# A change to a kernel

A Trainium2 kernel in raw Bass. Each change is traced through the code before it is run; then its result is given, and at the end why.

## The inputs

The reference program's inputs, by name, type and shape:

~~~text
x: float32 [1250, 768]
src: int32 [20000]
dst: int32 [20000]
L0_gnn_W1: float32 [1024, 768]
L0_gnn_att_src1: float32 [8, 128]
L0_gnn_att_dst1: float32 [8, 128]
L0_gnn_b1: float32 [1024]
L0_gnn_W2: float32 [768, 1024]
L0_gnn_att_src2: float32 [1, 768]
L0_gnn_att_dst2: float32 [1, 768]
L0_gnn_b2: float32 [768]
L0_mix_ln1_g: float32 [768]
L0_mix_ln1_b: float32 [768]
L0_mix_qkv_w: float32 [768, 2304]
L0_mix_qkv_b: float32 [2304]
L0_mix_w_orf: float32 [12, 64, 384]
L0_mix_proj_w: float32 [768, 768]
L0_mix_proj_b: float32 [768]
L0_mix_ln2_g: float32 [768]
L0_mix_ln2_b: float32 [768]
L0_mix_fc1_w: float32 [768, 3072]
L0_mix_fc1_b: float32 [3072]
L0_mix_fc2_w: float32 [3072, 768]
L0_mix_fc2_b: float32 [768]
L0_ffn_P: float32 [8, 768, 16]
L0_ffn_C: float32 [8, 64, 16]
L0_ffn_W1: float32 [8, 64, 16, 32]
L0_ffn_b1: float32 [8, 64, 32]
L0_ffn_W2: float32 [8, 64, 32, 16]
L0_ffn_b2: float32 [8, 64, 16]
L0_ffn_G1: float32 [128, 256]
L0_ffn_g1b: float32 [256]
L0_ffn_G2: float32 [256, 768]
L0_ffn_g2b: float32 [768]
L1_gnn_W1: float32 [768, 768]
L1_gnn_a_src1: float32 [8, 96]
L1_gnn_a_dst1: float32 [8, 96]
L1_gnn_b1: float32 [768]
L1_gnn_W2: float32 [768, 768]
L1_gnn_a_src2: float32 [1, 768]
L1_gnn_a_dst2: float32 [1, 768]
L1_gnn_b2: float32 [768]
L1_mix_W_qkv: float32 [768, 2304]
L1_mix_W_proj: float32 [768, 768]
L1_mix_b_proj: float32 [768]
L1_mix_gamma: float32 [768]
L1_mix_beta: float32 [768]
L1_mix_random_features: float32 [256, 64]
L1_ffn_w_in: float32 [512, 768]
L1_ffn_g_in: float32 [768]
L1_ffn_w_out: float32 [768, 256]
L1_ffn_g_out: float32 [256]
~~~

## The kernel

This version passes the check below. Parts that the changes do not touch are left out, as marked.

~~~python
from contextlib import ExitStack, contextmanager
import numpy as np
import concourse.bass as bass
from concourse import mybir
F32 = mybir.dt.float32
BF16 = mybir.dt.bfloat16
F32R = mybir.dt.float32r
F16 = mybir.dt.float16
I32 = mybir.dt.int32
I16 = mybir.dt.int16
ACT = mybir.ActivationFunctionType
ALU = mybir.AluOpType
# ... lines 13 to 15 left out
D = 768
NT = 10
TP = N // NT
KB = D // 128
HEADS = 12
HD = D // HEADS
HP = HEADS // 2
CHUNKS = [(0, 512), (512, 512), (1024, N - 1024)]
# ... lines 24 to 29 left out
ES, ER, EM, EH = 8, 16, 64, 32
EJ = EM * EH // 128
NPART = [(0, 0), (1, 0), (0, 1), (1, 1), (2, 0), (0, 2)]
LOGGED = (1, 3, 5, 7)
PLAIN = tuple(t for t in range(NT) if t not in LOGGED)
EXTRA = 128
RELEASED, RELEASED_AT = {}, []
def new_semaphore(nc, name):
    num = min(nc.free_semaphores, key=lambda n: (RELEASED.get(n, -1), n))
    return nc.alloc_semaphore(name, num=num)
class Stage:
    def __init__(self, nc, name):
        self.nc, self.name, self.sems = nc, name, []
# ... lines 43 to 45 left out
    def sb(self, name, shape, dt=F32):
        return self.ctx.enter_context(self.nc.sbuf_tensor(f"{self.name}_{name}", shape, dt))
    def ps(self, name, shape, dt=F32):
        return self.ctx.enter_context(self.nc.psum_tensor(f"{self.name}_{name}", shape, dt))
    def sem(self, name):
        s = new_semaphore(self.nc, f"{self.name}_{name}")
        self.sems.append(s)
        return s
# ... lines 54 to 60 left out
class Chain:
    def __init__(self, eng, sem, base=0):
        self.eng, self.sem, self.base, self.n = eng, sem, base, 0
    def done(self, ins):
        self.n += 1
        return ins.then_inc(self.sem, 1)
    def wait(self):
        self.eng.wait_ge(self.sem, self.base + self.n)
# ... lines 69 to 71 left out
def tokens(ap2d):
    return ap2d.rearrange("(t p) d -> p t d", p=TP)
def move_rows(eng, to, of, sem):
    eng.dma_start(to[0:ROWS], of[0:ROWS]).then_inc(sem, 16)
    eng.dma_start(to[ROWS:TP], of[ROWS:TP]).then_inc(sem, 16)
# ... lines 77 to 84 left out
    for _ in range(n):
        pe.matmul(bank[:, 0:256].rearrange("p (a n) -> p a n", a=2), ident[:], ident[:].unsqueeze(1).to_broadcast([128, 2, 128]),
                  start=True, stop=True)
class Edges:
    COLS, SLOTS = 8, 2
    def __init__(self, nc, sb, keys_d, adj_flat):
        self.nc, self.keys_d, self.adj_flat = nc, keys_d, adj_flat
        self.chunks = EC // self.COLS
        self.zero = sb("edge_zero", [TP, N // 2])
        self.key = sb("edge_key", [TP, EC])
        self.keys = sb("edge_keys", [TP, self.SLOTS, self.COLS * TP])
        self.weight = sb("edge_weight", [TP, TP], BF16)
        self.spare = sb("edge_spare", [TP, 1])
        self.off, self.val = sb("edge_off", [TP, EC], I32), sb("edge_val", [TP, EC])
        self.cleared = new_semaphore(nc, "edge_cleared")
        self.keys_ld = [new_semaphore(nc, f"edge_keys_ld{u}") for u in range(self.SLOTS)]
        self.cleared_n = 0
# ... lines 102 to 115 left out
    def __init__(self, nc, name, sb):
        self.room = sb(f"{name}_room", [128, NT * D])
        self.x = self.room[0:TP, :].rearrange("p (t d) -> p t d", t=NT)
        self.stored, self.stored_n = new_semaphore(nc, f"{name}_stored"), 32 * (NT // 2)
class EdgeCounts:
    def __init__(self, S, edges):
        self.edges, cols = edges, edges.COLS
        self.keys, self.keys_ld = edges.keys, edges.keys_ld
        self.total = S.sb("total", [TP, 2, cols])
        self.offset = S.sb("offset", [TP, 2, cols])
        self.summed, self.placed, self.ready = S.sem("edge_summed"), S.sem("edge_placed"), S.sem("edge_ready")
        self.added = [S.sem("added0"), S.sem("added1")]
        S.sems.append(edges.cleared)
        S.sems.extend(edges.keys_ld)
    def load(self, sp, k, u):
        sp.wait_ge(self.summed, (k - self.edges.SLOTS + 1) * self.edges.COLS)
        self.edges.load_keys(sp, k, u)
    def count(self, dve, k, u, nth):
        edges, cols = self.edges, self.edges.COLS
        own = bass.ds(k * cols, cols)
# ... lines 136 to 182 left out
        x_ld, gains_ld, low_ld, loaded = [S.sem(f"x_ld{g}") for g in range(pairs)], S.sem("gains_ld"), S.sem("low_ld"), S.sem("loaded")
# ... lines 184 to 333 left out
    def __init__(self, nc, name, sb, w_d):
        self.w, self.w_d = sb(f"{name}_w", [128, 2, KB, 128]), w_d
        self.loaded = new_semaphore(nc, f"{name}_first_ld")
    def load(self, sp):
        for k, c in enumerate((0, D)):
            sp.dma_start(self.w[:, k], kblocks(self.w_d)[:, :, c:c + 128]).then_inc(self.loaded, 16)
def performer_stage(nc, name, ident, y_parts, first, w_d, bias_cols, vbias_d, feat_d, per_head, m, scale, eps, out_d, edges=None, late=None, scan=None):
    mb_n = m // 128
    per = 512 // m
# ... lines 343 to 353 left out
    with Stage(nc, name) as S:
# ... lines 355 to 380 left out
        w_ld, w_high, w_split, o_st = S.sem("w_ld"), S.sem("w_high"), S.sem("w_split"), S.sem("o_st")
# ... lines 382 to 396 left out
        with nc.Block(no_gpsimd_drain=True) as block:
# ... lines 398 to 419 left out
                def store(g):
                    sp.wait_ge(o_kept, g * 4 + 5)
                    move_rows(sp, tokens(out_d)[:, :, bass.ds(g * 128, 128)], o[:], o_st)
# ... lines 423 to 465 left out
                def values(i, split):
                    g = i * 2
                    pe.wait_ge(w_split, split)
                    if not isinstance(i, int):
                        pe.wait_ge(exp_done, g * units + 1)
                    for t in range(NT):
                        if t >= 4 and t % 2 == 0:
                            pe.wait_ge(lo_done, g * 6 + 3 + t // 2 - 1)
                        for kb in range(KB):
                            for n, (yp, wp) in enumerate(passes):
                                ins = pe.matmul(wide[0:TP, phi_banks[t // 2], t % 2 * 256:t % 2 * 256 + 256],
                                                y_parts[yp][:, kb, t * TP:(t + 1) * TP], v_parts[wp][:, :, kb, :],
                                                start=(kb == 0 and n == 0), stop=(kb == KB - 1 and n == 2))
                        if t % 2 == 1:
                            ins.then_inc(v_proj, 1)
# ... lines 481 to 640 left out
            def _(dve):
# ... lines 642 to 658 left out
                def keep_values(i, first_bank=0, end=NT // 2):
                    for b in range(first_bank, end):
                        dve.wait_ge(v_proj, i * 5 + b + 1)
                        got = wide[0:TP, phi_banks[b], :].rearrange("p (t x c) -> p t x c", t=2, x=4)
                        to = v[:, 2 * b:2 * b + 2, :, 0:HD]
# ... lines 664 to 800 left out
class Shifts:
    def __init__(self, S, ident, heads, a_s, a_d, mx, a_s08, a_s02, shift_d, tps):
        self.ident, self.heads, self.shift_d, self.tps = ident, heads, shift_d, tps
        self.cols = a_s, a_d, mx, a_s08, a_s02
        self.m = S.sb("m", [TP, heads, NT])
        self.shift = S.sb("shift", [TP, 2, heads, NT])
        self.rows = S.sb("shift_rows", [heads * NT, 2, TP])
        self.chain, self.ready = S.sem("shift_chain"), S.sem("shift_ready")
        self.turned, self.kept, self.stored = S.sem("shift_turned"), S.sem("shift_kept"), S.sem("shift_stored")
    def make(self, dve):
        a_s, a_d, mx, a_s08, a_s02 = self.cols
        m, shift = self.m, self.shift
        steps_done = Chain(dve, self.chain)
        steps_done.done(dve.tensor_tensor(mx[:], mx[:], a_d[:], ALU.add))
        steps_done.done(dve.tensor_scalar(a_s02[:], a_s[:], 0.2, None, ALU.mult))
        steps_done.done(dve.tensor_scalar(a_s08[:], a_s[:], 0.8, None, ALU.mult))
        steps_done.wait()
        steps_done.done(dve.scalar_tensor_tensor(out=m[:], in0=mx[:], scalar=0.2, in1=mx[:], op0=ALU.mult, op1=ALU.max))
        steps_done.wait()
        dve.tensor_tensor(shift[:, 0], a_d[:], m[:], ALU.subtract).then_inc(self.ready, 1)
        dve.scalar_tensor_tensor(out=shift[:, 1], in0=a_d[:], scalar=0.2, in1=m[:],
                                 op0=ALU.mult, op1=ALU.subtract).then_inc(self.ready, 1)
# ... lines 823 to 827 left out
    def keep(self, dve):
        for r in range(2):
            dve.wait_ge(self.turned, r + 1)
            dve.tensor_copy(self.rows[:, r, :], self.tps(r)[0:self.heads * NT, 0:TP]).then_inc(self.kept, 1)
    def store(self, sp):
        sp.wait_ge(self.kept, 2)
        sp.dma_start(self.shift_d[:, 0:self.heads * N].rearrange("r (a n) -> a r n", n=TP), self.rows[:]).then_inc(self.stored, 16)
class FirstShift:
    def __init__(self, nc, name, sh, shift_d):
        self.sh, self.shift_d = sh, shift_d
        self.loaded = [new_semaphore(nc, f"{name}_first_sh_ld{u}") for u in range(2)]
    def load(self, sp):
# ... lines 840 to 849 stand in the diff
    first_of = {t0: p for p, (t0, _) in enumerate(pieces)}
    half = D // 2
    turns = [("a", 0)]
# ... lines 853 to 857 left out
    with Stage(nc, name) as S:
# ... lines 859 to 875 left out
        split, full_ready = S.sem("split"), S.sem("full_ready")
        xn_ld, x_ld = ([S.sem(f"{s}{p}") for p in range(len(pieces))] for s in ("xn_ld", "x_ld"))
        a_ld = [S.sem(f"a_ld{t}") for t in range(NT)]
        w_ld, bias_ld = [S.sem(f"w_ld{kb}") for kb in range(KB)], S.sem("bias_ld")
        centred = S.sem("centred")
        w_high, w_split, a_high, a_split = (S.sem(s) for s in ("w_high", "w_split", "a_high", "a_split"))
        rows_ld, chain = S.sem("rows_ld"), S.sem("chain")
# ... lines 883 to 889 stand in the diff
        shifts = Shifts(S, ident, *shift_of, lambda r: tps[:, r, KB * 128:KB * 128 + 128]) if shift_of is not None else None
        with nc.Block(no_gpsimd_drain=True) as block:
            @block.sync
            def _(sp):
                def load_tiles(to, src_d, sem, p):
                    tiles = slice(*pieces[p])
                    move_rows(sp, to[:, tiles, :], tokens(src_d)[:, tiles, :], sem[p])
                def load_a(t):
                    move_rows(sp, a[:, t, :], attn_d[t * TP:(t + 1) * TP, :], a_ld[t])
                def load_w(kb):
                    sp.dma_start(w[:, kb, :], w_d[kb * 128:(kb + 1) * 128, :]).then_inc(w_ld[kb], 16)
# ... lines 901 to 916 left out
                if shifts is not None:
                    shifts.store(sp)
                load_tiles(h, xn_d, xn_ld, 1)
                sp.wait_ge(w_split, KB)
                load_tiles(x, x_d, x_ld, 1)
                for t in range(5, NT):
                    load_a(t)
                load_tiles(h, xn_d, xn_ld, 2)
                load_tiles(x, x_d, x_ld, 2)
# ... lines 926 to 933 stand in the diff
                        move_rows(sp, tokens(sum_d)[:, t - 1:t + 1, :], late.tiles[:], late.stored)
# ... lines 935 to 942 stand in the diff
                    n = nth[kind, t]
                    if kind == "y":
                        pe.wait_ge(normed, t + 1)
# ... lines 946 to 959 left out
                for t in range(NT):
# ... lines 961 to 965 left out
                    for kb in range(KB):
                        if t == 0:
                            pe.wait_ge(w_split, kb + 1)
# ... lines 969 to 982 left out
            def _(act):
# ... lines 984 to 990 left out
                def keep_a(t):
# ... lines 992 to 995 left out
                    act.copy(aT_hi[:, t % 2], turned_a(t)).then_inc(a_high, 1)
                def high_w(kb):
                    act.wait_ge(w_ld[kb], 16)
# ... lines 999 to 1029 left out
            def _(dve):
# ... lines 1031 to 1063 left out
                def total(t):
# ... lines 1065 to 1068 left out
                    else:
# ... lines 1070 to 1073 left out
                        to = late.tiles[:, t - NT + 2, :] if late is not None and t >= NT - 2 else x[:, t, :]
# ... lines 1075 to 1103 left out
def fc1_stage(nc, ident, yT, w_d, bias_cols, hidden, mask_d, rows_d, mx, next_cols, next_d, counts_d, logs_d):
# ... lines 1105 to 1109 left out
    with Stage(nc, "fc1") as S:
# ... lines 1111 to 1115 left out
        w_ld = [S.sem("w_ld0"), S.sem("w_ld1")]
        bias_ld, w_high, w_split, done, kept = (S.sem(s) for s in ("bias_ld", "w_high", "w_split", "done", "kept"))
        scan = MaxScan(S, mask_d, rows_d, 8, mx, room)
        next_st = S.sem("next_st")
        counts, log, absent = S.sb("counts", [TP, N], I16), S.sb("log", [TP, N]), S.sb("absent", [TP, N])
        counts_ld, at_least_one, absent_set, logged, log_ready, log_st = (S.sem(s) for s in (
            "counts_ld", "at_least_one", "absent_set", "logged", "log_ready", "log_st"))
        with nc.Block(no_gpsimd_drain=True) as block:
            @block.sync
            def _(sp):
                sp.dma_start(bias[:], bias_cols).then_inc(bias_ld, 16)
                def load(g, u):
                    sp.dma_start(w[:, u], kblocks(w_d)[:, :, bass.ds(g * 128, 128)]).then_inc(w_ld[u], 16)
# ... lines 1129 to 1230 left out
class LateSums:
    SLOTS = 4
    def __init__(self, nc, acc):
        self.acc = acc
        self.stored = [new_semaphore(nc, f"late_sums_st{u}") for u in range(self.SLOTS)]
    def wait(self, sp):
        for u in range(self.SLOTS):
            sp.wait_ge(self.stored[u], 32 * len(range(u, NT, self.SLOTS)))
def fc2_stage(nc, hidden, w_d, bias_d, more_bias_d, sum_d, ahead, ident, shift_of, first, late, expert_parts):
    groups = [(0, 4), (4, 3), (7, 3)]
    kb_n = 4 * KB
    steps = [(g, k) for g in range(len(groups)) for k in range(kb_n)]
    WR, HL, AS = 4, 3, LateSums.SLOTS
    wide, half = 4 * TP, D // 2
    with Stage(nc, "fc2") as S:
# ... lines 1246 to 1251 left out
        w_ld = [S.sem(f"w_ld{u}") for u in range(WR)]
        acc_ld = [S.sem(f"acc_ld{u}") for u in range(AS)]
        bias_ld, bias_ready, based, ahead_ld = (S.sem(s) for s in ("bias_ld", "bias_ready", "based", "ahead_ld"))
        w_high, w_split, x_high, x_split, step_done, o_done, summed = (S.sem(s) for s in (
# ... lines 1256 to 1263 left out
        def wait_step(eng, i):
            g, k = steps[i]
            if k == kb_n - 1:
                eng.wait_ge(o_done, sum(groups[g]))
            else:
                eng.wait_ge(step_done, g * (kb_n - 1) + k + 1)
        with nc.Block(no_gpsimd_drain=True) as block:
            @block.sync
            def _(sp):
                def load_acc(t):
                    if t >= AS:
                        sp.wait_ge(stored[t % AS], 32 * (t // AS))
                    move_rows(sp, acc[:, t % AS, :], sum_d[t * TP:(t + 1) * TP, :], acc_ld[t % AS])
                def store(t):
                    sp.wait_ge(summed, t + 1)
                    move_rows(sp, sum_d[t * TP:(t + 1) * TP, :], acc[:, t % AS, :], stored[t % AS])
                for i, (g, k) in enumerate(steps):
                    if i >= WR:
# ... lines 1282 to 1290 stand in the diff
                        move_rows(sp, more[:], row_bcast(more_bias_d, TP), bias_ld)
                    if i == kb_n + WR:
                        sp.wait_ge(x_split, kb_n)
                    if i >= kb_n + WR and i % 4 == 0 and i // 4 - KB - 1 < len(ahead):
                        move_rows(sp, *ahead[i // 4 - KB - 1], ahead_ld)
                    if i == 42:
                        shifts.store(sp)
# ... lines 1298 to 1300 left out
                    if k == 6 and g:
                        for t in range(sum(groups[g - 1]) - groups[g - 1][1], sum(groups[g - 1])):
                            store(t)
# ... lines 1304 to 1306 left out
                for t in range(groups[-1][0], NT):
                    store(t)
                sp.wait_ge(shifts.stored, 16)
                sp.wait_ge(ahead_ld, 32 * len(ahead))
# ... lines 1311 to 1317 stand in the diff
                for i, (g, k) in enumerate(steps):
                    t0, tn = groups[g]
                    u = i % HL
# ... lines 1321 to 1325 left out
                    pe.wait_ge(w_split, i + 1)
# ... lines 1327 to 1343 left out
            def _(act):
                for i, (g, k) in enumerate(steps):
# ... lines 1346 to 1349 left out
                    act.copy(x_hi[:, u, 0:tn * TP], rows_of(g, k)).then_inc(x_high, 1)
                    act.wait_ge(w_ld[i % WR], 16 * (i // WR + 1))
                    act.copy(w_hi[:, u, :], w[:, i % WR, :]).then_inc(w_high, 1)
# ... lines 1353 to 1389 left out
class Counts:
    SLOTS = 3
    def __init__(self, adj_d, mask_d, counts_d):
        self.adj_d, self.mask_d, self.counts_d = adj_d, mask_d, counts_d
def gat_project_stage(nc, name, ident, x_d, k, act_kind, bias_d, w_d, heads, width, asrc_d, adst_d, h, a_s, a_d, rows_d,
                      ahead=(), h_d=None, ternary=None, edges=None, first=None):
    kb_n = k // 128
# ... lines 1397 to 1399 left out
    hh = max(heads // 2, 1)
    with Stage(nc, name) as S:
# ... lines 1402 to 1414 left out
        ahead_ld, h_st = S.sem("ahead_ld"), S.sem("h_st")
        if h is None:
            h = S.sb("h", [TP, NT, heads, width + 1])
        w_ld, att_ld, bias_ld = [S.sem(f"w_ld{u}") for u in range(ws)], S.sem("att_ld"), S.sem("bias_ld")
        w_high, w_split, x_high = S.sem("w_high"), S.sem("w_split"), S.sem("x_high")
# ... lines 1420 to 1423 left out
        if edges is not None:
            slots = edges.SLOTS
            adj = S.sb("adj", [TP, slots, 2, N])
            mask = S.sb("mask", [TP, NT, N], BF16)
            counts = S.sb("counts", [TP, N], I16)
# ... lines 1429 to 1723 left out
class Ternary:
    def __init__(self, win_d, wout_d, rounded_d, wmean):
        self.weights = ((win_d, KB, 2 * wout_d.shape[0]), (wout_d, wout_d.shape[0] // 128, D))
        self.rounded_d, self.wmean = rounded_d, wmean
class BitRows:
    def __init__(self, sb, ternary, gin_d):
        self.weights, self.wmean, self.rounded_d = ternary.weights, ternary.wmean, ternary.rounded_d
        self.gin_d = gin_d
        self.quantised = [sb(f"w{k}q", [128, kb_n, cols], BF16) for k, (_, kb_n, cols) in enumerate(self.weights)]
        self.q = sb("q", [TP, NT, D], BF16)
        self.amax = sb("amax", [TP, NT])
class MaxScan:
    def __init__(self, S, mask, rows_d, heads, mx, room=None, slots=2, base=0):
        self.base = base
        self.rows_d, self.heads, self.mx, self.slots = rows_d, heads, mx, slots
        self.mask_d = None if len(mask.shape) == 3 else mask
        if room is not None:
            self.mask, self.row, self.sums = room
        else:
            self.mask = mask if self.mask_d is None else S.sb("mask", [TP, NT, N], BF16)
            self.row = S.sb("row", [TP, slots, N])
            self.sums = S.sb("sums", [TP, 2, N], BF16)
        self.top = S.sb("top", [TP, 2, NT])
        self.mask_ld, self.row_ld = S.sem("mask_ld"), [S.sem("row_ld0"), S.sem("row_ld1")]
        self.top_done, self.scanned, self.paced = S.sem("top_done"), S.sem("scanned"), S.sem("paced")
    def load(self, eng):
        for hd in range(self.heads):
            u = hd % self.slots
            if hd >= self.slots:
                eng.wait_ge(self.top_done, (hd - self.slots + 1) * NT)
            move_rows(eng, self.row[:, u, :], row_bcast(self.rows_d[hd * N:(hd + 1) * N], TP), self.row_ld[u])
            if hd == 0 and self.mask_d is not None:
                move_rows(eng, self.mask[:], tokens(self.mask_d), self.mask_ld)
# ... lines 1757 to 1761 left out
    def tiles(self, dve, hd, u, d0, d1):
        for d in range(d0, d1):
            dve.tensor_tensor_reduce(self.sums[:, d % 2, :], self.mask[:, d, :], self.row[:, u, :], 1.0, NEG,
# ... lines 1765 to 1767 left out
                dve.nop().then_inc(self.paced, 1)
    def finish(self, dve, hd, u):
        dve.tensor_copy(self.mx[:, bass.ds(hd, 1), :], self.top[:, u:u + 1, :]).then_inc(self.scanned, 1)
    def head(self, dve, hd, u, n):
# ... lines 1772 to 1778 stand in the diff
    PR, LEAD = NT // 2, 5
    np_, nl = len(PLAIN), len(LOGGED)
    order = [0, 2, 1, 4, 3, 6, 5, 8, 7, 9]
    pos = {s: k for k, s in enumerate(order)}
    with Stage(nc, name) as S:
        h = S.sb("h", [TP, NT, heads, w])
# ... lines 1785 to 1789 left out
        o = [S.sb("o", [TP, NT, per]), ahead.last]
        ops = S.ps("ops", [128, 2, 4, 512])
        sh_ld, o_st = first.loaded, [S.sem("o_st0"), S.sem("o_st1")]
        S.sems.extend(first.loaded)
        if late is not None:
# ... lines 1795 to 1800 stand in the diff
        def wait_weights(eng, hd, s):
            if s in LOGGED:
                eng.wait_ge(p_logged, hd * nl + nl + LOGGED.index(s) + 1)
            else:
                eng.wait_ge(p_done, hd * np_ + np_ + PLAIN.index(s) + 1)
        with nc.Block(no_gpsimd_drain=True) as block:
            @block.sync
            def _(sp):
                for u in range(2):
                    sp.nop().then_inc(o_st[u], 32)
                def load(hd, u):
                    for r in range(2):
# ... lines 1813 to 1835 stand in the diff
                    sp.wait_ge(late.stored, 32)
                for u in range(2):
                    sp.wait_ge(o_st[u], 32 * (heads // 2) + 32 - 32 * u)
            @block.gpsimd
            def _(pool):
                def mask(hd):
                    for n, s in enumerate(LOGGED):
                        pool.wait_ge(u_done, hd * NT + s + 1)
                        for r0, r1 in ((0, ROWS), (ROWS, TP)):
                            pool.dma_start(e[r0:r1, s, :], logs_d[n, r0:r1, :], accum_op=ALU.add).then_inc(masked[n], 16)
# ... lines 1846 to 1848 left out
            def _(act):
                def keep_out(hd, u, t):
                    b = t // 3
                    if t == 0:
                        act.wait_ge(rden_ready, hd + 1)
                        act.wait_ge(o_st[u], (hd - u) * 16 + 32)
                    act.activation(o[u][:, t, :], ops[0:TP, u, b, t % 3 * w:t % 3 * w + per], ACT.Copy,
                                   scale=rden[:, t:t + 1]).then_inc(o_kept, 1)
                def body(hd, last=None):
                    for k, s in enumerate(order):
                        if s in LOGGED:
                            act.wait_ge(masked[LOGGED.index(s)], hd * 32 + 32)
                            act.wait_ge(p_used, hd * NT + pos[s] + PR + 1)
                            act.activation(p[:, pos[s] % PR, :], e[:, s, :], ACT.Exp,
                                           bias=a_s02[:, bass.ds(hd, 1), s]).then_inc(p_logged, 1)
                        else:
                            act.wait_ge(u_done, hd * NT + s + 1)
                            act.activation(e[:, s, :], e[:, s, :], ACT.Exp,
                                           bias=a_s02[:, bass.ds(hd, 1), s]).then_inc(e_done, 1)
# ... lines 1868 to 1880 left out
            def _(dve):
# ... lines 1882 to 1904 left out
                def weights(hd, u, last=None, more=True):
                    for s in range(NT):
                        if s == 3 and last is not None:
                            scales(*last)
                        if isinstance(hd, int) and hd == 0:
                            for n in begin[s]:
                                ahead_of(hd, u, n, more)
                        else:
                            ahead_of(hd, u, s + LEAD, more)
# ... lines 1914 to 1919 stand in the diff
                with dve.Fori(0, heads // 2 - 1) as i:
                    for u in range(2):
                        weights(i * 2 + u + 1, 1 - u, (i * 2 + u, u))
                weights(heads - 1, 1, (heads - 2, 0), more=False)
                scales(heads - 1, 1)
            @block.tensor
            def _(pe):
# ... lines 1927 to 1941 left out
                pe.wait_ge(o_kept, heads * NT + NT)
                keep_warm(pe, ops[:, 0, 0, :], ident, 6)
class OneHeadIn:
    def __init__(self, nc, name, k, width, bias_d, w_d, asrc_d, adst_d):
        self.nc, self.name, self.kb_n, self.ctx, self.w_ctx = nc, name, k // 128, ExitStack(), ExitStack()
        self.last, self.stored_n = self.sb(self.ctx, "last", [TP, NT, width]), k - width
        self.bias, self.att = self.sb(self.ctx, "bias", [TP, k]), self.sb(self.ctx, "att", [TP, 2, D])
        self.w = self.sb(self.w_ctx, "w", [128, self.kb_n, D])
        self.from_d = bias_d, w_d, asrc_d, adst_d
        self.w_ld, self.rows_ld = new_semaphore(nc, f"{name}_w_ld"), new_semaphore(nc, f"{name}_rows_ld")
    def sb(self, ctx, s, shape, dt=F32):
        return ctx.enter_context(self.nc.sbuf_tensor(f"{self.name}_{s}", shape, dt, side="right"))
# ... lines 1954 to 1963 stand in the diff
class FirstCounts:
    def __init__(self, nc, name, tiles, counts_d):
        self.tiles, self.counts_d, self.loaded = tiles, counts_d, new_semaphore(nc, f"{name}_first_counts_ld")
    def load(self, sp):
        move_rows(sp, self.tiles[:], tokens(self.counts_d)[:, 0:2, :], self.loaded)
def one_head_project_stage(nc, name, ident, x_d, k, act_kind, own, mask_d, first, h_hi, h_lo, a_s08, a_s02, sh):
    kb_n = k // 128
# ... lines 1971 to 1973 left out
    with Stage(nc, name) as S:
        w, w_hi, w_lo = own.w, S.sb("w_hi", [128, kb_n, D], F32R), own.low_parts(S.ctx)
        bias, att = own.bias, own.att
        S.sems += [own.w_ld, own.rows_ld]
# ... lines 1978 to 1996 left out
        w_high, w_split, x_high = S.sem("w_high"), S.sem("w_split"), S.sem("x_high")
# ... lines 1998 to 2221 left out
def one_head_attend_stage(nc, name, ident, counts_d, first, h_hi, h_lo, a_s08, a_s02, sh, base_d, x, mv, eps=None, xT=None, bit=None, more=None):
# ... lines 2223 to 2229 left out
    with Stage(nc, name) as S:
        later = S.sb("counts", [TP, NT - 2, N], I16)
# ... lines 2232 to 2244 left out
            shift, ascale = S.sb("shift", [TP, NT]), S.sb("ascale", [TP, NT])
# ... lines 2246 to 2273 left out
        with nc.Block(no_gpsimd_drain=True) as block:
# ... lines 2275 to 2399 left out
            def _(dve):
# ... lines 2401 to 2463 left out
                for i in range(END if bit is not None else count + 2):
# ... lines 2465 to 2470 left out
                    if 0 <= i - 1 < count:
# ... lines 2472 to 2474 left out
                        if j < NT and s % 2 == 0:
                            dve.wait_ge(counts_ld[s // 2] if s >= 2 else first.loaded, 32)
                        dve.scalar_tensor_tensor(out=e[:, j % US, 0:wd], in0=e[:, j % US, 0:wd], scalar=1.0,
                                                 in1=first.tiles[:, s, cols] if s < 2 else later[:, s - 2, cols], op0=ALU.min, op1=ALU.mult).then_inc(p_done, 1)
                    if 0 <= i - 2 < count:
# ... lines 2480 to 2482 left out
                        dve.tensor_tensor(lo[:, j % PR, 0:wd], e[:, j % US, 0:wd], hi[:, j % PR, 0:wd].bitcast(F32),
                                          ALU.subtract).then_inc(lo_done, 1)
# ... lines 2485 to 2509 left out
class RouterIn:
    def __init__(self, nc, p_d):
        self.p_d, self.loaded = p_d, new_semaphore(nc, "router_p_ld")
    def place(self, sb):
        self.pw = sb("router_pw", [128, KB, 128])
    def load(self, sp):
        sp.dma_start(self.pw[:], kblocks(self.p_d)).then_inc(self.loaded, 16)
class ExpertParts:
    def __init__(self, w1_d, parts_d):
        self.w1_d, self.parts_d = w1_d, parts_d
    def place(self, S):
        self.w1, self.pieces = S.sb("e_w1", [128, EM * EH]), S.sb("e_w1p", [128, 3, EM * EH], BF16)
# ... lines 2522 to 2541 stand in the diff
        self.z, self.w1 = sb("z", [128, 2, N], BF16), sb("w1", [128, 2, EM * EH], BF16)
        self.w2, self.b2 = sb("w2", [128, 2, EJ + 1, ER]), sb("b2", [EM, 2, 32])
        self.b1 = sb("b1", [128, ES, EJ])
        self.from_d = z_parts_d, w1_parts_d, b1_d, w2_d, b2_d
    def load_parts(self, sp, s, u, sem):
        z_parts_d, w1_parts_d, _, _, _ = self.from_d
        rows = slice(s * ER, (s + 1) * ER)
# ... lines 2549 to 2551 left out
    def load_bias(self, sp, sem):
        of = self.from_d[2].rearrange("s (m hh j) -> hh m s j", hh=2, j=EJ)
        for hh in range(2):
            sp.dma_start(self.b1[hh * EM:(hh + 1) * EM], of[hh]).then_inc(sem, 16)
    def load_second(self, sp, s, u, sem):
        w2_d, b2_d = self.from_d[3:]
        of = w2_d[s].rearrange("(mi hh jt) j r -> hh mi j jt r", mi=4, hh=2)
        for hh in range(2):
            for mi in range(4):
                sp.dma_start(self.w2[hh * EM + mi:(hh + 1) * EM:4, u, 0:EJ, :], of[hh, mi]).then_inc(sem, 16)
        sp.dma_start(self.b2[:, u, 0:ER], b2_d[s]).then_inc(sem, 16)
def router_stage(nc, ident, xT, ahead, c_d, z_parts_d, wT, doubled, g2_cols, g2_d, first):
    sm = ES * EM
    with Stage(nc, "router") as S:
        pw = ahead.pw
        S.sems.append(ahead.loaded)
        cb = S.sb("cb", [128, sm])
        zT, zr = S.sb("zT", [128, N]), S.sb("zr", [128, N])
        zp = S.sb("zp", [128, 3, N], BF16)
        raw, less, e = (S.sb(s, [TP, 2, ES, EM]) for s in ("raw", "less", "e"))
# ... lines 2572 to 2576 left out
        zps = S.ps("zps", [128, 3, 512])
        wps = S.ps("wps", [128, 2, 512])
        c_ld = S.sem("c_ld")
        z_done, z_kept, s_done, s_kept = (S.sem(s) for s in ("z_done", "z_kept", "s_done", "s_kept"))
# ... lines 2581 to 2587 stand in the diff
            return ((t + 1) * TP - 1) // 512
        with nc.Block(no_gpsimd_drain=True) as block:
            @block.sync
            def _(sp):
# ... lines 2592 to 2600 left out
                sp.wait_ge(z_split, 3)
                sp.dma_start(z_parts_d.rearrange("k p n -> p k n"), zp[:]).then_inc(parts_st, 16)
# ... lines 2603 to 2605 left out
                for t0, t1 in ((0, 4), (4, 8), (8, NT)):
                    cols = slice(t0 * TP, t1 * TP)
                    sp.wait_ge(w_kept, 2 * t1)
                    for two in range(2):
                        here, there = slice(two * EM, (two + 1) * EM), slice((1 - two) * EM, (2 - two) * EM)
                        sp.dma_start(wT[there, two:ES:2, cols], wT[here, two:ES:2, cols]).then_inc(doubled, 16)
                sp.wait_ge(g2_st, 16)
                sp.wait_ge(parts_ld, 16 * 2 * 2 * len(NPART))
# ... lines 2614 to 2627 stand in the diff
                    c0, cn = CHUNKS[c]
                    for kb in range(KB):
                        ins = pe.matmul(zps[:, c, 0:cn], pw[:, kb, :], xT[:, kb, c0:c0 + cn],
                                        start=(kb == 0), stop=(kb == KB - 1))
                    ins.then_inc(z_done, 1)
                def scores(t):
                    pe.wait_ge(z_kept, chunk_of(t) + 1)
                    if t >= 2:
                        pe.wait_ge(s_kept, t - 1)
                    pe.matmul(sps[0:TP, t % 2, :], zT[:, t * TP:(t + 1) * TP], cb[:], start=True, stop=True).then_inc(s_done, 1)
                pe.wait_ge(ahead.loaded, 16)
# ... lines 2639 to 2657 left out
            def _(act):
                def keep_scores(t):
# ... lines 2660 to 2663 left out
                    act.copy(raw[:, t % 2].rearrange("p s m -> p (s m)"), sps[0:TP, t % 2, :]).then_inc(s_kept, 1)
# ... lines 2665 to 2668 left out
                def keep_weights(t):
                    cols = slice(t * TP, (t + 1) * TP)
                    got = wps[:, t % 2, :].rearrange("p (b n) -> p b n", b=4)[:, :, 0:TP]
                    act.wait_ge(turned, t + 1)
                    for two in range(2):
                        here = slice(two * EM, (two + 1) * EM)
                        act.copy(wT[here, two:ES:2, cols], got[here]).then_inc(w_kept, 1)
                def keep_latent(c):
# ... lines 2677 to 2682 stand in the diff
                exps(0)
                keep_latent(1)
                keep_latent(2)
                for t in range(NT):
                    if t and t + 1 < NT:
                        keep_scores(t + 1)
                    if t:
# ... lines 2690 to 2695 stand in the diff
                dve.memset(cb[:], 0.0).then_inc(cb_zero, 1)
                dve.memset(first.b2[:, :, ER:32], 0.0).then_inc(cleared, 1)
                dve.memset(first.w2[:, :, EJ, :], 0.0).then_inc(cleared, 1)
                def best_of(t):
# ... lines 2700 to 2704 left out
                def take(t):
# ... lines 2706 to 2710 left out
                    dve.tensor_tensor(e[:, u], raw[:, u], best, ALU.subtract).then_inc(diff, 1)
# ... lines 2712 to 2745 left out
def expert_stage(nc, first, wT, doubled, combT, comb_stored, g2_d, x, mix_weights):
# ... lines 2747 to 2751 left out
    with Stage(nc, "expert") as S:
# ... lines 2753 to 2762 left out
        with nc.Block(no_gpsimd_drain=True) as block:
# ... lines 2764 to 2784 left out
            def _(pe):
# ... lines 2786 to 2795 left out
                def sums(q):
# ... lines 2797 to 2840 left out
class MixWeights:
    def __init__(self, nc, w1_d, b1_cols, w2_d):
        self.from_d = w1_d, b1_cols, w2_d
        self.loaded = new_semaphore(nc, "mix_w_ld")
    def place(self, sb):
        self.w1, self.b1, self.w2 = sb("mix_w1", [128, 2, 128]), sb("mix_b1", [128, 2]), sb("mix_w2", [128, 2, D])
    def load(self, sp):
        w1_d, b1_cols, w2_d = self.from_d
        sp.dma_start(self.b1[:], b1_cols).then_inc(self.loaded, 16)
        sp.dma_start(self.w1[:], w1_d.rearrange("p (g n) -> p g n", g=2)).then_inc(self.loaded, 16)
        sp.dma_start(self.w2[:], kblocks(w2_d)).then_inc(self.loaded, 16)
# ... lines 2852 to 2876 left out
        def piece(q):
            return tps[:, q % 2, 0:KB // 2 * 128].rearrange("p (kb n) -> p kb n", kb=KB // 2)[:, :, 0:TP]
# ... lines 2879 to 2998 left out
        loaded = S.sem("loaded")
# ... lines 3000 to 3182 left out
def gat_one_head(nc, name, ident, x_d, k, act_kind, own, counts_d, mask_d, base_d, x_of, mv_of,
                 eps=None, xT_of=None, bit_of=None, more=None):
    with ExitStack() as ctx:
        h_hi, h_lo = (ctx.enter_context(nc.sbuf_tensor(f"{name}_{s}", [TP, NT, D + 2], F32R)) for s in ("h_hi", "h_lo"))
        sh = ctx.enter_context(nc.sbuf_tensor(f"{name}_sh", [TP, 2, N], F32))
        a_s08, a_s02 = (ctx.enter_context(nc.sbuf_tensor(f"{name}_{s}", [TP, NT], F32)) for s in ("a_s08", "a_s02"))
        first = FirstCounts(nc, name, ctx.enter_context(nc.sbuf_tensor(f"{name}_counts01", [TP, 2, N], I16)), counts_d)
# ... lines 3190 to 3198 left out
def gps_two_layers(nc, inp, out_d):
# ... lines 3200 to 3203 left out
    xn_d, attn_d, sum_d, x2_d = (dram(s, [N, D]) for s in ("xn_d", "attn_d", "sum_d", "x2_d"))
    counts_d = dram("counts_d", [N, N], I16)
    h0_d, h1_d = dram("h0_d", [N, 8 * 129]), dram("h1_d", [N, 8 * 97])
# ... lines 3207 to 3210 left out
    logs_d = dram("logs_d", [len(LOGGED), TP, N])
    g1a_d, g1b_d = dram("g1a_d", [N, 7 * 128]), dram("g1b_d", [N, 7 * 96])
    rows_d, shift_d = dram("rows_d", [8 * N]), dram("shift_d", [2, 8 * N])
# ... lines 3214 to 3217 left out
    def sb(ctx, name, shape, dt=F32, side="left"):
        return ctx.enter_context(nc.sbuf_tensor(name, shape, dt, side=side))
    def high_low(ctx, name, side="left"):
        return sb(ctx, f"{name}_hi", [128, KB, N], F32R, side), sb(ctx, f"{name}_lo", [128, KB, N], F32R, side)
    with ExitStack() as top:
        ident = sb(top, "ident", [128, 128])
# ... lines 3224 to 3226 left out
        with ExitStack() as ctx:
            edges = Edges(nc, lambda s, shape, dt=F32: sb(ctx, s, shape, dt), keys_d, adj_flat)
            late = LateRows(nc, "xn", lambda s, shape: sb(ctx, s, shape))
# ... lines 3230 to 3239 left out
        with ExitStack() as graph:
            with ExitStack() as mlp:
# ... lines 3242 to 3249 left out
                first_shift = FirstShift(nc, "gat00att", rows[:, 0:4 * N].rearrange("p (u r n) -> p u r n", u=2, r=2), shift_d)
                counts = rows[:, 4 * N:4 * N + NT * N // 2].bitcast(I16).rearrange("p (t n) -> p t n", t=NT)
                a_s08, a_s02 = (rows[:, c0:c0 + 8 * NT].rearrange("p (h t) -> p h t", h=8) for c0 in (9 * N, 9 * N + 8 * NT))
                sums = LateSums(nc, sb(mlp, "late_sums", [TP, LateSums.SLOTS, D], side="right"))
# ... lines 3254 to 3257 left out
            own = OneHeadIn(nc, "gat01proj", 1024, 128, inp["L0_gnn_b1"], inp["L0_gnn_W2"],
                            inp["L0_gnn_att_src2"], inp["L0_gnn_att_dst2"])
            gat_attend_stage(nc, "gat00att", ident, counts, 8, 128, a_s08, a_s02, shift_d, g1a_d, h0_d, own, logs_d, first_shift, sums=sums)
        with ExitStack() as layer:
            with ExitStack() as ffn:
# ... lines 3263 to 3269 left out
                with ExitStack() as ctx:
# ... lines 3271 to 3277 left out
                    doubled = new_semaphore(nc, "router_doubled")
                    router_stage(nc, ident, xT, router_in, inp["L0_ffn_C"], z_parts_d, wT, doubled, inp["L0_ffn_g2b"], g2_d, first)
                    combT, comb_stored = xT[:, 0, :], new_semaphore(nc, "comb_stored")
                    expert_stage(nc, first, wT, doubled, combT, comb_stored, g2_d, x1, mix_weights)
                parts = high_low(layer, "y1")
                mix_stage(nc, ident, combT, comb_stored, mix_weights, x1, 1e-5, x2_d, xn_d, parts)
            first = FirstWeights(nc, "perf1", lambda s, shape: sb(layer, s, shape), inp["L1_mix_W_qkv"])
            gat_project_stage(nc, "gat10proj", ident, xn_d, D, None, None, inp["L1_gnn_W1"], 8, 96,
                              inp["L1_gnn_a_src1"], inp["L1_gnn_a_dst1"], None, a_s, a_d, rows_d, h_d=h1_d, ternary=ternary, first=first)
            performer_stage(nc, "perf1", ident, parts, first, inp["L1_mix_W_qkv"], None, None, inp["L1_mix_random_features"], False, 256,
                            1.0, 1e-6, attn_d, scan=(mask_d, rows_d, 8, mx))
# ... lines 3289 to 3302 stand in the diff
                                      lambda: sb(ctx, "mv3", [TP, NT, 2], side="right"),
                                      bit_of=lambda: BitRows(lambda s, shape, dt=F32: sb(ctx, f"bitrows_{s}", shape, dt, side="right"),
                                                             ternary, inp["L1_ffn_g_in"]))
            bitlinear_stage(nc, ident, x3, bit, inp["L1_ffn_g_out"], out_d)
# ... lines 3307 to 3349 left out
~~~

## The check

Each version is built for the chip and then run in the instruction-level simulator with its race detector on. The run must end, and the outputs must be finite and agree with the reference within bounds. A version can fail by a data race, a semaphore race, a deadlock, NaN or inf, wrong values, a read of memory that it has not written, or a refusal by the build. The simulator fills memory that was never written with NaN and refuses most reads of bytes that still belong to an earlier tile.

## Change 1, to the kernel above

~~~diff
--- before.py
+++ after.py
@@ -840,10 +840,17 @@
         for u in range(2):
             for r in range(2):
                 move_rows(sp, self.sh[:, u, r, :], row_bcast(self.shift_d[r, u * N:(u + 1) * N], TP), self.loaded[u])
+class PlainCounts:
+    def __init__(self, nc, name, tiles, counts_d):
+        self.tiles, self.counts_d = tiles, counts_d
+        self.loaded = {s: new_semaphore(nc, f"{name}_counts_ld{s}") for s in PLAIN}
+    def load(self, sp):
+        for s in PLAIN:
+            move_rows(sp, self.tiles[:, s, :], tokens(self.counts_d)[:, s, :], self.loaded[s])
 class LateStore:
     def __init__(self, nc, name, tiles):
         self.tiles, self.stored = tiles, new_semaphore(nc, f"{name}_late_st")
-def proj_stage(nc, name, ident, attn_d, w_d, bias_d, xn_d, x_d, sum_d, eps, gain, shift, yT, ahead=(), more_shift_d=None,
+def proj_stage(nc, name, ident, attn_d, w_d, bias_d, xn_d, x_d, sum_d, eps, gain, shift, yT, counts=None, more_shift_d=None,
                shift_of=None, first=None, late=None):
     turn = yT is not None
     pieces = [(0, 2), (2, 5), (5, NT)]
@@ -883,7 +890,6 @@
         turned, kept, y_kept, h_done, h_read, var_ready, std_ready = (S.sem(s) for s in (
             "turned", "kept", "y_kept", "h_done", "h_read", "var_ready", "std_ready"))
         normed, sum_ready, stored = S.sem("normed"), S.sem("sum_ready"), S.sem("stored")
-        ahead_ld = S.sem("ahead_ld")
         def turned_a(t):
             n = nth["a", t]
             return tps[:, n % 2, 0:KB * 128].rearrange("p (kb n) -> p kb n", kb=KB)[:, :, 0:TP]
@@ -926,8 +932,8 @@
                 if first is not None:
                     sp.wait_ge(shifts.stored, 16)
                     first.load(sp)
-                for to, src_d in ahead:
-                    move_rows(sp, to, src_d, ahead_ld)
+                if counts is not None:
+                    counts.load(sp)
                 for t in range(1, NT, 2):
                     sp.wait_ge(sum_ready, t + 1)
                     if late is not None and t == NT - 1:
@@ -935,8 +941,6 @@
                     else:
                         move_rows(sp, tokens(sum_d)[:, t - 1:t + 1, :], x[:, t - 1:t + 1, :], stored)
                 sp.wait_ge(stored, 32 * NT // 2 - (32 if late is not None else 0))
-                if ahead:
-                    sp.wait_ge(ahead_ld, 32 * len(ahead))
             @block.tensor
             def _(pe):
                 def turn_tile(kind, t):
@@ -1282,9 +1286,9 @@
                         sp.wait_ge(w_split, i - WR + 1)
                     sp.dma_start(w[:, i % WR, :], w_d[k * 128:(k + 1) * 128, :]).then_inc(w_ld[i % WR], 16)
                     t0, tn = groups[g]
-                    if i == 20:
+                    if i == 4:
                         expert_parts.load(sp)
-                    if i == 50:
+                    if i == 56:
                         expert_parts.store(sp)
                     if i == 10:
                         move_rows(sp, bias[:], row_bcast(bias_d, TP), bias_ld)
@@ -1311,7 +1315,7 @@
                 sp.wait_ge(expert_parts.stored, 16)
             @block.gpsimd
             def _(pool):
-                expert_parts.make(pool)
+                expert_parts.make(pool, lambda eng, n: eng.wait_ge(w_split, 6 + 2 * n))
             @block.tensor
             def _(pe):
                 keep_warm(pe, ops[:, 3, :], ident, 9)
@@ -1772,7 +1776,7 @@
         self.start(dve, hd, u, n)
         self.tiles(dve, hd, u, 0, NT)
         self.finish(dve, hd, u)
-def gat_attend_stage(nc, name, ident, adj, heads, width, a_s08, a_s02, shift_d, out_d, h_d, ahead, logs_d, first, late=None, sums=None):
+def gat_attend_stage(nc, name, ident, adj, heads, width, a_s08, a_s02, shift_d, out_d, h_d, ahead, logs_d, first, late=None, sums=None, counts=None):
     per = width
     w = per + 1
     banks = [(0, 3), (3, 3), (6, 3), (9, 1)]
@@ -1795,6 +1799,8 @@
             S.sems.append(late.stored)
         if sums is not None:
             S.sems.extend(sums.stored)
+        if counts is not None:
+            S.sems.extend(counts.loaded.values())
         u_done, e_done, p_done, p_used = (S.sem(s) for s in ("u_done", "e_done", "p_done", "p_used"))
         chain, rden_ready, o_kept = (S.sem(s) for s in ("chain", "rden_ready", "o_kept"))
         p_logged, masked = S.sem("p_logged"), [S.sem(f"masked{n}") for n in range(nl)]
@@ -1813,23 +1819,22 @@
                         move_rows(sp, sh[:, u, r, :], row_bcast(shift_d[r, bass.ds(hd * N, N)], TP), sh_ld[u])
                 def store(hd, u):
                     sp.wait_ge(o_kept, hd * NT + 3 * NT)
-                    move_rows(sp, tokens(out_d)[:, :, bass.ds(hd * per, per)], o[u][:], o_st[u])
+                    move_rows(sp, tokens(out_d)[:, :, hd * per:(hd + 1) * per], o[u][:], o_st[u])
                 for t in range(NT):
                     move_rows(sp, h[:, t].rearrange("p h w -> p (h w)"), h_d[t * TP:(t + 1) * TP, :], h_ld[t])
                 if sums is not None:
                     sums.wait(sp)
-                ahead.load(sp)
-                def next_rows(hd, u):
+                def next_rows(hd):
                     sp.wait_ge(u_done, (hd - 1) * NT)
-                    load(hd, u)
-                next_rows(2, 0)
-                next_rows(3, 1)
+                    load(hd, hd % 2)
+                next_rows(2)
+                next_rows(3)
                 store(0, 0)
-                with sp.Fori(1, heads // 2 - 1) as i:
-                    next_rows(i * 2 + 2, 0)
-                    store(i * 2 - 1, 1)
-                    next_rows(i * 2 + 3, 1)
-                    store(i * 2, 0)
+                for hd in range(4, heads):
+                    next_rows(hd)
+                    ahead.load_weights(sp, (2 * hd - 8, 2 * hd - 7))
+                    store(hd - 3, (hd - 3) % 2)
+                ahead.load_rows(sp)
                 store(heads - 3, 1)
                 store(heads - 2, 0)
                 if late is not None:
@@ -1914,6 +1919,8 @@
                         if s not in LOGGED:
                             dve.wait_ge(e_done, hd * np_ + PLAIN.index(s) + 1)
                             dve.wait_ge(p_used, hd * NT + pos[s] + PR + 1)
+                            if counts is not None and isinstance(hd, int) and hd == 0:
+                                dve.wait_ge(counts.loaded[s], 32)
                             dve.scalar_tensor_tensor(out=p[:, pos[s] % PR, :], in0=e[:, s, :], scalar=1.0, in1=adj[:, s, :],
                                                      op0=ALU.min, op1=ALU.mult).then_inc(p_done, 1)
                 weights(0, 0)
@@ -1954,10 +1961,12 @@
     def low_parts(self, ctx):
         self.w_ctx.close()
         return self.sb(ctx, "w_lo", [128, self.kb_n, D], F32R)
-    def load(self, sp):
-        bias_d, w_d, asrc_d, adst_d = self.from_d
-        for kb in range(self.kb_n):
-            sp.dma_start(self.w[:, kb, :], w_d[kb * 128:(kb + 1) * 128, :]).then_inc(self.w_ld, 16)
+    def load_weights(self, sp, blocks):
+        for kb in blocks:
+            if kb < self.kb_n:
+                sp.dma_start(self.w[:, kb, :], self.from_d[1][kb * 128:(kb + 1) * 128, :]).then_inc(self.w_ld, 16)
+    def load_rows(self, sp):
+        bias_d, _, asrc_d, adst_d = self.from_d
         move_rows(sp, self.bias[:], row_bcast(bias_d, TP), self.rows_ld)
         move_rows(sp, self.att[:, 0, :], row_bcast(asrc_d, TP), self.rows_ld)
         move_rows(sp, self.att[:, 1, :], row_bcast(adst_d, TP), self.rows_ld)
@@ -2522,20 +2531,28 @@
         self.w1_ld, self.split, self.less, self.stored = (S.sem(s) for s in ("e_w1_ld", "e_w1_split", "e_w1_less", "e_w1_st"))
     def load(self, sp):
         sp.dma_start(self.w1[:], self.w1_d.rearrange("s r n -> (s r) n")).then_inc(self.w1_ld, 16)
-    def make(self, pool):
+    PIECES = 4
+    def make(self, pool, pace):
         tiles = self.w1[:].rearrange("p (m hh j) -> p j hh m", hh=2, j=EJ)
-        def piece(k):
-            return self.pieces[:, k, :].rearrange("p (j hh m) -> p j hh m", hh=2, j=EJ)
+        step, done = EJ // self.PIECES, 0
         pool.wait_ge(self.w1_ld, 16)
         for k in range(3):
-            if k:
-                pool.wait_ge(self.less, k)
-            pool.tensor_copy(piece(k), tiles).then_inc(self.split, 1)
-            if k < 2:
-                pool.wait_ge(self.split, k + 1)
-                pool.tensor_tensor(tiles, tiles, piece(k), ALU.subtract).then_inc(self.less, 1)
+            to = self.pieces[:, k, :].rearrange("p (j hh m) -> p j hh m", hh=2, j=EJ)
+            for n in range(self.PIECES):
+                js = slice(n * step, (n + 1) * step)
+                pace(pool, done)
+                done += 1
+                if k:
+                    pool.wait_ge(self.less, (k - 1) * self.PIECES + n + 1)
+                pool.tensor_copy(to[:, js], tiles[:, js]).then_inc(self.split, 1)
+            for n in range(self.PIECES if k < 2 else 0):
+                js = slice(n * step, (n + 1) * step)
+                pace(pool, done)
+                done += 1
+                pool.wait_ge(self.split, k * self.PIECES + n + 1)
+                pool.tensor_tensor(tiles[:, js], tiles[:, js], to[:, js], ALU.subtract).then_inc(self.less, 1)
     def store(self, sp):
-        sp.wait_ge(self.split, 3)
+        sp.wait_ge(self.split, 3 * self.PIECES)
         sp.dma_start(self.parts_d.rearrange("k p n -> p k n"), self.pieces[:]).then_inc(self.stored, 16)
 class ExpertIn:
     def __init__(self, sb, z_parts_d, w1_parts_d, b1_d, w2_d, b2_d):
@@ -2581,7 +2598,7 @@
         best_ready, taken, diff, exp_done, chosen, summed, scaled, weighed = (S.sem(s) for s in (
             "best_ready", "taken", "diff", "exp_done", "chosen", "summed", "scaled", "weighed"))
         turned, w_kept = S.sem("turned"), S.sem("w_kept")
-        z_split, pchain = S.sem("z_split"), S.sem("pchain")
+        z_split, z_less = S.sem("z_split"), S.sem("z_less")
         parts_st, g2_st, parts_ld, w_ld = (S.sem(s) for s in ("parts_st", "g2_st", "parts_ld", "w_ld"))
         cb_zero, cleared = S.sem("cb_zero"), S.sem("cleared")
         def chunk_of(t):
@@ -2614,14 +2631,10 @@
                 sp.wait_ge(w_ld, 16 * (2 + 2 * 9))
             @block.gpsimd
             def _(pool):
-                steps_done = Chain(pool, pchain)
                 pool.wait_ge(z_kept, 3)
-                for k in range(3):
-                    nc.gpsimd.tensor_copy(zp[:, k, :], zT[:] if k == 0 else zr[:]).then_inc(z_split, 1)
+                for k in range(2):
                     pool.wait_ge(z_split, k + 1)
-                    if k < 2:
-                        steps_done.done(nc.gpsimd.tensor_tensor(zr[:], zT[:] if k == 0 else zr[:], zp[:, k, :], ALU.subtract))
-                        steps_done.wait()
+                    nc.gpsimd.tensor_tensor(zr[:], zT[:] if k == 0 else zr[:], zp[:, k, :], ALU.subtract).then_inc(z_less, 1)
             @block.tensor
             def _(pe):
                 def latent(c):
@@ -2677,6 +2690,12 @@
                     c0, cn = CHUNKS[c]
                     act.wait_ge(z_done, c + 1)
                     act.copy(zT[:, c0:c0 + cn], zps[:, c, 0:cn]).then_inc(z_kept, 1)
+                def split_latent(k):
+                    if k:
+                        act.wait_ge(z_less, k)
+                    else:
+                        act.wait_ge(z_kept, len(CHUNKS))
+                    act.copy(zp[:, k, :], zT[:] if k == 0 else zr[:]).then_inc(z_split, 1)
                 keep_latent(0)
                 keep_scores(0)
                 keep_scores(1)
@@ -2690,6 +2709,8 @@
                         exps(t)
                     if t:
                         keep_weights(t - 1)
+                    if t in (1, 3, 5):
+                        split_latent(t // 2)
                 keep_weights(NT - 1)
             @block.vector
             def _(dve):
@@ -3289,14 +3310,15 @@
         with ExitStack() as graph:
             counts = sb(graph, "counts1", [TP, NT, N], I16)
             a_s08, a_s02 = (sb(graph, f"{s}_1", [TP, 8, NT]) for s in ("a_s08", "a_s02"))
+            plain_counts = PlainCounts(nc, "gat10att", counts, counts_d)
             late = LateStore(nc, "proj1", sb(graph, "late1", [TP, 2, D]))
             first_shift = FirstShift(nc, "gat10att", sb(graph, "sh1", [TP, 2, 2, N]), shift_d)
             proj_stage(nc, "proj1", ident, attn_d, inp["L1_mix_W_proj"], inp["L1_mix_b_proj"], xn_d, x2_d, sum_d,
-                       1e-5, inp["L1_mix_gamma"], inp["L1_mix_beta"], None, ahead=[(counts[:], tokens(counts_d))], more_shift_d=inp["L1_gnn_b2"],
+                       1e-5, inp["L1_mix_gamma"], inp["L1_mix_beta"], None, counts=plain_counts, more_shift_d=inp["L1_gnn_b2"],
                        shift_of=(8, a_s, a_d, mx, a_s08, a_s02, shift_d), first=first_shift, late=late)
             own = OneHeadIn(nc, "gat11proj", D, 96, inp["L1_gnn_b1"], inp["L1_gnn_W2"],
                             inp["L1_gnn_a_src2"], inp["L1_gnn_a_dst2"])
-            gat_attend_stage(nc, "gat10att", ident, counts, 8, 96, a_s08, a_s02, shift_d, g1b_d, h1_d, own, logs_d, first_shift, late)
+            gat_attend_stage(nc, "gat10att", ident, counts, 8, 96, a_s08, a_s02, shift_d, g1b_d, h1_d, own, logs_d, first_shift, late, counts=plain_counts)
         with ExitStack() as ctx:
             x3, _, bit = gat_one_head(nc, "gat11", ident, g1b_d, D, "elu", own, counts_d, mask_d, sum_d,
                                       lambda: sb(ctx, "x3", [TP, NT, D], side="right"),
~~~

### Trace

1. The diff, hunk by hunk.
 - `PlainCounts`: a dict of six semaphores keyed by PLAIN = (0,2,4,6,8,9). `load` moves one `counts` tile per key.
 - `proj_stage`: `ahead` becomes `counts`. `ahead_ld`, its loads and its final wait go, and `counts.load(sp)` comes in.
 - `fc2_stage`: `expert_parts.load` moves from i 20 to 4, the store from 50 to 56, and `make` gains a pace lambda on `w_split`.
 - `gat_attend_stage`: `counts` argument, six semaphores into `S.sems`, the SP Fori loop unrolled, `ahead.load` split into `load_weights` and `load_rows`, and a DVE wait on `counts.loaded[s]`.
 - `OneHeadIn`: `load` is split in two.
 - `ExpertParts.make`: four pieces per pass, and `store` waits for 12.
 - `router_stage`: `pchain` becomes `z_less`, and the three copies into `zp` move from Pool to ACT at t = 1, 3, 5.
 - Top level: `plain_counts` is built and passed to both stages.

2. Counts tiles. Old code filled all ten tiles of `counts1`; new code fills six. Is an unfilled tile read? The printed consumer is `in1=adj[:, s, :]` under `if s not in LOGGED`, so s is 0,2,4,6,8,9. LOGGED tiles take `Exp` into `p` with masks from `logs_d`. Tiles 1,3,5,7 are not read in the printed lines; lines 1882 to 1904 are not shown. The one-head stage receives `counts_d` and not the tile.

3. Removed wait in `proj_stage`. The count loads can now be in flight when the block ends. Who orders them before the first read? `dve.wait_ge(counts.loaded[s], 32)` stands before the operation when hd is the int 0. `weights(0, 0)` covers s = 0..9, so all six are awaited. `move_rows` adds 16 twice and each tile has its own semaphore, so 32 means both halves landed, as the Trainium skill's DMA page requires of a full count. Later heads follow on the same DVE queue after those waits. Both row halves are int16 to int16, so there is no cast.

4. Are those semaphores cleared too early or left dirty? They are not in proj's `S.sems`, so proj's end does not clear them. They join the attend stage's list, where every one has been awaited by DVE before the stage ends. `counts1` lives in `graph`, which spans both stages, so no other tile takes its bytes while the DMAs run. Layer 0 passes no `counts`, and the new branches test for None.

5. Unrolled SP loop, heads = 8. Old trips i = 1, 2 gave next 4, store 1, next 5, store 2, next 6, store 3, next 7, store 4. New hd = 4..7 gives next 4, store(1,1); next 5, store(2,0); next 6, store(3,1); next 7, store(4,0). Then stores 5 and 6. Slot hd%2 equals the old u in each. `next_rows(4)` waits `u_done` 30, the end of head 2 that held slot 0. `next_rows(7)` waits 60, the end of head 5 on slot 1. `store(4,0)` waits `o_kept` 70. All match the old values.

6. Can ACT starve for a store? `keep_out` for head 3 on slot 1 waits `o_st[1]` at 2*16+32 = 64, which is the initial 32 plus store 1. Store 1 is issued at hd = 4 after `next_rows(4)` (u_done 30). Weight DMAs between them carry no wait. No cycle arises beyond the old order.

7. Own weights. Blocks are (0,1), (2,3), (4,5), (6,7). With k = 1024, kb_n = 8 and all eight load. With k = 768, kb_n = 6 and the guard drops 6 and 7. The total on `w_ld` stays 16*kb_n. `rows_ld` gets the same three `move_rows`. `own` may reuse the bytes of `late_sums` on the right side, and `sums.wait(sp)` still precedes every load. The project stage's waits on `w_ld` are not printed. The final count is unchanged, and the loads were not awaited in the printed attend lines before either, so nothing printed depended on their earliness.

8. `ExpertParts.make`. EJ = 16, so step = 4, and each slice is [128, 4, 2, 64] on both sides, a partition and three free dims. It is SBUF only, so Pool can reach it. Pass k = 0: copies n = 0..3 raise `split` to 4. Subtract n waits split n+1, writes `tiles[:, js]`, and raises `less` to 4. Pass k = 1: copy n waits less n+1, so copy 0 needs 1 and copy 3 needs 4; split goes to 8. Subtract n waits 4+n+1, and less goes to 8. Pass k = 2: copy n waits 4+n+1, and split reaches 12. Could value n+1 be met by another piece's increment? The Trainium skill's GPSIMD page says a core starts instruction N+1 after finishing its share of N, so full completions follow issue order. Different js name disjoint j, hence disjoint elements, so a later copy beside an earlier subtract shares no bytes.

9. Pace. `done` runs 0..19 (8+8+4), so the waits are 6, 8, ... 44. `w_split` reaches 72 over 3*24 steps. SP loads at i = 4 after waiting w_split 1. At i = 56 it has already issued weights 0..56 and waited 53, above 44. `split` 12 therefore comes without needing anything SP still holds back. `store` reads `pieces` after 12. Does the early load hit busy bytes? `w1` is an `S.sb` tile of its own in this stage; the placement line is not shown, and no printed line gives its bytes to another tile.

10. Router. ACT, t = 1: `split_latent(0)` waits `z_kept` 3, which its own three copies raise before the loop; it writes zp[0], z_split 1. Pool, after z_kept 3 and z_split 1, writes zr = zT - zp0, z_less 1. ACT, t = 3: waits 1, copies zr to zp[1], z_split 2. Pool waits 2 and rewrites zr. That wait orders both ACT's read of zr and, through z_less 1, Pool's earlier write. ACT, t = 5: waits 2, writes zp[2], z_split 3. SP waits 3 before storing all three planes, so none is unwritten.

11. Is there a cycle through the later `z_split`? SP now stalls until t = 5 of ACT, then waits `w_kept` 8, which ACT meets at t = 4. The printed ACT waits name `z_done`, `turned`, `z_less` and `z_kept`, fed by PE, Pool or ACT itself, and none needs SP's later work. ACT casting fp32 SBUF to bf16 SBUF is an ordinary write. Any rounding difference in one plane falls into the next residual, so the three-way sum stays tight.

12. Leftover names. `ahead.load` in the attend stage is replaced by the two new calls, while the router's `ahead` is `RouterIn`. `steps_done` in the router went with its only printed users. The only printed `make` call passes the lambda. The semaphore total rises by a handful.

13. Forecast. No fault follows from the printed lines. The riskiest new access is DVE reading `adj[:, s, :]` while its DMA may still be in flight from the earlier stage, and `dve.wait_ge(counts.loaded[s], 32)` at head 0 closes it. What remains is the hidden `w_ld` waits and hidden placement, so a pass is expected.

Verdict before the run: it passes the check (chance of passing: 90 in 100).

### Result

The version passed the check. It also gave the right result on a Trainium2 chip.

## Why change 1 passed

A near version failed with a data race:

~~~text
RaceCondition: Single-core race (core 0)
READ(router_zT) without proper synchronization with prior op WRITE(router_zT) which is Activation instruction #1193, but this READ is only synchronized with Activation instructions through #1192.
Prior Instruction I-15145 : ACT TensorCopy wait:S[router_z_done]>=2 out=[dt.float32@router_zT_set+512:[[1250, 128], [1, 512]]] in=[dt.float32@router_zps_set+512:[[1536, 128], [1, 512]]]  update:S[router_z_kept]++1
Current Instruction I-15158 : ACT TensorCopy out=[dt.bfloat16@router_zp_set:[[3750, 128], [1, 1250]]] in=[dt.float32@router_zT_set:[[1250, 128], [1, 1250]]]  update:S[router_z_split]++1
~~~

From that version to this one:

~~~diff
--- before.py
+++ after.py
@@ -2694,4 +2694,6 @@
                     if k:
                         act.wait_ge(z_less, k)
+                    else:
+                        act.wait_ge(z_kept, len(CHUNKS))
                     act.copy(zp[:, k, :], zT[:] if k == 0 else zr[:]).then_inc(z_split, 1)
                 keep_latent(0)
~~~

The tightest new access is ACT's first copy in `split_latent(0)`: it reads all of `zT`, which ACT itself wrote in three `keep_latent` copies shortly before. The line that keeps it right is `act.wait_ge(z_kept, len(CHUNKS))`: each `keep_latent` copy adds one to `z_kept`, so 3 means all three chunks have completed.

The near version lacks only that `else` branch. Its message names the pair: an ACT copy that writes 512 columns of `router_zT` from offset 512 (chunk 1, I-15145), and the ACT copy into `router_zp` that reads all 1250 columns (I-15158). The message's rule is that a read must be synchronised with the earlier write even on one engine; there it was synchronised only through Activation #1192, while the write is #1193. The Trainium skill measures on trn2 that the DRAIN after every DVE op does not make a same-engine read-after-write safe on DVE, and reports the same stale read for a ScalarE accumulator output used as the next `scale`; for this ACT pair with other copies between, chip harm was not run.

In the kernel before the change, Pool made this read behind `pool.wait_ge(z_kept, 3)`. Later passes are covered by `z_less`. The counts reads are closed by `dve.wait_ge(counts.loaded[s], 32)`, and the chip run gave right results.

The trace in hindsight. Step 10 decided it: "waits `z_kept` 3, which its own three copies raise", though it noted the wait as a count and did not say that the same-engine read needs it. Step 13 ranked the DVE counts read as riskiest; that is a real risk, but the near version broke on ACT's read of `zT`. Step 7 called the reuse of `late_sums` bytes a possibility ("may reuse"), and the `w_ld` waits that it leans on are left out; step 9 rested on the hidden placement of `e_w1`, step 2 on left-out DVE lines. The pass settles these in the simulator. The counts recheck: pace 6 to 44 over 20 calls, `split` 12, `o_kept` 70, `u_done` 60.

To carry over. When a copy moves onto the engine that produced its input, check that it still waits on the producer's completion semaphore for every chunk it reads, since queue order alone does not satisfy the race detector.
